# A change to a kernel

A Trainium2 kernel in raw Bass. Each change is traced through the code before it is run; then its result is given, and at the end why.

## The inputs

From the reference program:

~~~python
kernel_name = 'mk_xattn_ffn_d2_seqx_r8_412e62'
~~~

The reference program's inputs, by name, type and shape:

~~~text
x: float32 [8, 128, 256]
ctx_2048: float32 [8, 128, 256]
L0_xattn_encoding: float32 [2, 1, 1, 256, 8]
L0_xattn_Wq: float32 [128, 128]
L0_xattn_bq: float32 [128]
L0_xattn_Wk: float32 [128, 128]
L0_xattn_bk: float32 [128]
L0_xattn_Wv: float32 [128, 128]
L0_xattn_bv: float32 [128]
L0_xattn_Wm: float32 [128, 128]
L0_xattn_bm: float32 [128]
L0_ffn_router_weight: float32 [16, 256]
L0_ffn_e_bias: float32 [16]
L0_ffn_w_up: float32 [16, 256, 128]
L0_ffn_w_down: float32 [16, 128, 256]
L0_ffn_shared_up: float32 [256, 512]
L0_ffn_shared_down: float32 [512, 256]
L1_xattn_Wq: float32 [256, 256]
L1_xattn_Wk: float32 [256, 256]
L1_xattn_Wv: float32 [256, 256]
L1_ffn_W: float32 [256, 256]
L1_ffn_bias: float32 [256]
L1_ffn_rw1: float32 [64, 256]
L1_ffn_rb1: float32 [64]
L1_ffn_rw2: float32 [32, 64]
L1_ffn_rb2: float32 [32]
L1_ffn_A: float32 [16, 16, 256]
L1_ffn_B: float32 [16, 256, 16]
L1_ffn_gates: float32 [16]
~~~

## The kernel

This version passes the check below. Parts that the changes do not touch are left out, as marked.

~~~python
from contextlib import ExitStack
import numpy as np
import concourse.bass as bass
from concourse import mybir
F32 = mybir.dt.float32
BF16 = mybir.dt.bfloat16
I32 = mybir.dt.int32
ALU = mybir.AluOpType
ACT = mybir.ActivationFunctionType
AX_X = mybir.AxisListType.X
P = 128
NB = 8
D = 256
# ... lines 14 to 18 left out
ROWS = 64
# ... lines 20 to 22 left out
SETS = 3
PAIRS = 8
NE = 16
INTER = 128
SHARED = 512
NCH = NE + SHARED // INTER
TOK = NB * P
# ... lines 30 to 35 stand in the diff
    def then(self, ins):
        self.n += 1
        ins.then_inc(self.sem, 1)
        self.eng.wait_ge(self.sem, self.base + self.n)
    def enter(self, i, per):
        self.start, self.per, self.base, self.n = self.base + self.n, per, self.base + self.n + i * per, 0
    def leave(self, times):
        assert self.n == self.per, self.n
        self.base, self.n = self.start + times * self.per, 0
def build(nc, t, out):
    with ExitStack() as ctx:
        def sb(name, shape, dt=F32):
            return ctx.enter_context(nc.sbuf_tensor(name, shape, dt))
        def sem(name):
            return ctx.enter_context(nc.semaphore(name))
        psum = ctx.enter_context(nc.psum_tensor("psum", [P, 8, 512], F32))
        xall = sb("xall", [P, NB, D])
# ... lines 53 to 55 left out
        eye = sb("eye", [P, P])
        eye16 = sb("eye16", [P, P], BF16)
        ctx_all = sb("ctx_all", [P, NB, D])
        xn = [sb(f"xn{i}", [P, D]) for i in range(2)]
        stats = sb("stats", [P, NB, 6])
        mv = sb("mv", [P, NB, 2])
        rstd = sb("rstd", [P, NB])
# ... lines 63 to 66 left out
        qk = sb("qk", [P, 2, D])
        qk_rest = sb("qk_rest", [P, 2, D])
        parts = [sb(f"parts{i}", [P, 2, 3, D], BF16) for i in range(2)]
        qstk = [sb(f"qstk{i}", [P, PAIRS, D], BF16) for i in range(SETS)]
        kstk = [sb(f"kstk{i}", [P, PAIRS, D], BF16) for i in range(SETS)]
# ... lines 72 to 76 left out
        prob = [sb(f"prob{i}", [P, 2 * 512]) for i in range(3)]
# ... lines 78 to 84 left out
        wup = sb("wup", [P, 2, NCH, INTER])
        wdn = sb("wdn", [P, NCH, D])
        wr = sb("wr", [P, 2, NE])
        rows = sb("rows", [P, 4 * NE + D])
        xnT = sb("xnT", [P, 2, TOK])
        lgT = sb("lgT", [NE, TOK])
        sc = sb("sc", [P, NB, NE])
# ... lines 92 to 98 stand in the diff
        comb = sb("comb", [P, NB, NE])
        rel = [sb(f"rel{i}", [P, HALF]) for i in range(2)]
        act2 = [sb(f"act2{i}", [P, HALF]) for i in range(2)]
# ... lines 102 to 113 left out
        eh = sb("eh", [2 * RH, HALF // 2])
        zh = sb("zh", [2 * RH, HALF // 2])
# ... lines 116 to 121 stand in the diff
        eye_in = sem("eye_in")
        ctx_in = [sem(f"ctx_in{i}") for i in range(3)]
        ctx_rest = sem("ctx_rest")
        xn_ready = sem("xn_ready")
        misc_full = sem("misc_full")
        misc_free = sem("misc_free")
        st_full = sem("st_full")
# ... lines 129 to 140 left out
        parts_out = [sem(f"parts_out{i}") for i in range(SETS)]
# ... lines 142 to 152 left out
        w2_in = sem("w2_in")
        sig_ready = sem("sig_ready")
        h_full = sem("h_full")
        relu_done = sem("relu_done")
        a_done = sem("a_done")
        y_full = sem("y_full")
        y_free = sem("y_free")
# ... lines 160 to 165 left out
        delta_done = sem("delta_done")
# ... lines 167 to 172 stand in the diff
            return psum[:, 4 + (u % 3 if u < A_END else u % 2), :]
        def exp_buf(k):
# ... lines 175 to 180 stand in the diff
        MAXES.update({b: [[(b + 1, k + 2) if k < 6 else (b + 2, k - 6)] for k in range(8)] for b in range(1, 6)})
        MAXT = {0: {2: (0, 1), 8: (1, 0), 14: (1, 1)}, 7: {}}
        MAXT.update({b: {6: (b + 1, 0), 14: (b + 1, 1)} for b in range(1, 7)})
        def a_uses(b, spot):
# ... lines 185 to 198 left out
        PRO_AT, N_PRO = {}, 0
# ... lines 200 to 202 left out
        A_AT, A_END = {}, N_PRO
# ... lines 204 to 208 left out
        def first_use(start, uses, steps, flags, b):
            if isinstance(b, int):
                return start + sum(count(uses, steps, flags, x) for x in range(b))
            per = count(uses, steps, flags, 1)
            return start + count(uses, steps, flags, 0) - per + per * b
# ... lines 214 to 228 stand in the diff
                   (6, 6): ("dh", 0), (7, 3): ("dlg", 0)}
        def c_uses(spot, o, m, t, pqk, late):
            u = [("v",)] if m and spot == 0 else []
            u += [("qkT",)] if t and spot == 3 else []
# ... lines 233 to 249 left out
        def y_banks(y):
            return psum[:, 2:4, :] if y % 2 == 0 else psum[:, 6:8, :]
        def stack_rows(par, ten, half):
            return scr[par, ten].rearrange("(k r) n -> r k n", r=P)[:, 4 * half:4 * half + 4, :]
        def parts_count(b):
            return 96 * (b // SETS + 1) + 16 * (b % SETS == 0)
# ... lines 256 to 268 left out
        def _(sp):
# ... lines 270 to 290 left out
            def first_to_dram():
                src = parts[0]
# ... lines 293 to 346 left out
            for dst, name in ((wc[:], "wc"), (wd[:], "wd"), (wb[:], "wb"), (w1[:], "w1"), (w2[:], "w2"),
                              (nrb1[:, 0:1], "rb1")):
                sp.dma_start(dst, t[name]).then_inc(w2_in, 16)
# ... lines 350 to 354 left out
                write_parts(parts[b0 % 2], b0 % 2, parts_c[b0 % 2])
# ... lines 356 to 361 stand in the diff
                for half in range(2):
                    stack_c_from_dram(b, 0, half)
            def slot_c(b0, i, shape):
                b = b0 + 2 * i
                o, m, t2, pqk, late = c_flags(shape)
                if t2:
                    parts_c_to_dram(b0 + 2, i)
                    sp.wait_ge(st_full, NB * PAIRS + b * C_STEPS + 4)
# ... lines 370 to 376 left out
            for b in range(NB):
                sp.wait_ge(result, b + 1)
                sp.dma_start(out[b], xall[:, b, :]).then_inc(out_done, 16)
            sp.wait_ge(out_done, 16 * NB)
        @block.tensor
        def _(pe):
            def project(b, w, bank):
                src = xn[b % 2][:] if w == 0 else ctx_all[:, b, :]
# ... lines 385 to 460 left out
            def a_use(use, bank, u):
# ... lines 462 to 476 left out
                else:
# ... lines 478 to 482 left out
                    last.then_inc(misc_full, 1)
            for b in range(NB):
                for spot in range(2 * PAIRS):
# ... lines 486 to 494 left out
                    for use in a_uses(b, spot):
                        a_use(use, misc(A_AT[use]), A_AT[use])
            def transposes(blocks, bank):
                for n, blk in enumerate(blocks):
# ... lines 499 to 525 stand in the diff
                u = A_END + n
                pe.wait_ge(misc_free, u - 1 if n else u)
# ... lines 528 to 534 stand in the diff
                    up(0, 0)
                    up(0, 1)
                    down(0, 0)
                elif use[0] == "lgT":
# ... lines 539 to 544 left out
                    last.then_inc(misc_full, 1)
# ... lines 546 to 548 left out
                else:
                    pe.wait_ge(misc_free, u)
                    for b in range(NB):
# ... lines 552 to 563 stand in the diff
                    transposes([xn[n % 2][:, f * P:(f + 1) * P] for f in range(2)], bank)
                elif kind == "dh":
# ... lines 566 to 570 left out
                    last.then_inc(misc_full, 1)
                else:
# ... lines 573 to 575 left out
                    last.then_inc(misc_full, 1)
            def c_use(kind, b, par, bank, u):
                if kind == "xT":
                    pe.wait_ge(xn_ready, 2 * NB + b + 1)
                    transposes([xn[par][:, f * P:(f + 1) * P] for f in range(2)], bank)
                elif kind == "cT":
                    transposes([ctx_all[:, b, f * P:(f + 1) * P] for f in range(2)], bank)
                elif kind == "qk":
                    pe.wait_ge(misc_free, u)
                    for ten, src in enumerate((xT1, ctxT[par])):
                        for f in range(2):
                            last = nc.tensor.matmul(bank[:, ten * D:(ten + 1) * D], src[:, f, :],
                                                    wc[:, f, ten * D:(ten + 1) * D], start=(f == 0), stop=(f == 1))
                    last.then_inc(misc_full, 1)
                elif kind == "qkT":
                    transposes([qkn[:, ten, f * P:(f + 1) * P] for ten in range(2) for f in range(2)], bank)
                elif kind == "v":
                    for f in range(2):
                        last = nc.tensor.matmul(bank[:, 0:D], ctxT[par][:, f, :], wc[:, f, 2 * D:3 * D],
                                                start=(f == 0), stop=(f == 1))
                    last.then_inc(misc_full, 1)
                else:
                    pe.wait_ge(o3_ready, NB + b + 1)
                    transposes([o3[:, f * P:(f + 1) * P] for f in range(2)], bank)
            def scores_c(b, par, k, first=False):
                if not first:
                    pe.wait_ge(exp_done, NB * PAIRS + b * C_STEPS + k)
                for pp in range(2):
                    for ch in range(2):
                        for s in range(2):
                            at, rows = 2 * pp + ch, slice(ROWS * s, ROWS * s + ROWS)
# ... lines 607 to 610 left out
                last.then_inc(st_full, 1)
            def pv_c(b, par, k):
                pe.wait_ge(exp_done, NB * PAIRS + b * C_STEPS + k + 2)
# ... lines 614 to 616 left out
                for pp in range(2):
                    for j in range(4):
                        h = 4 * pp + j
                        at = 4 * (j % 2) + 2 * pp + j // 2
                        g = 2 * (k % 2) + pp
                        last = nc.tensor.matmul(pv_bank(k // 2)[32 * j:32 * j + 32, g * P:(g + 1) * P],
# ... lines 623 to 643 stand in the diff
                o, m, t2, pqk, late = flags = c_flags(shape)
                n = 0
                for spot in range(2 * C_STEPS):
# ... lines 647 to 678 left out
            def wide(b):
# ... lines 680 to 731 left out
        def _(act):
            def exps(b, k):
                act.wait_ge(st_full, b * PAIRS + k + 1)
                nc.scalar.activation(prob[(b * PAIRS + k) % 3][:], exp_buf(k).rearrange("p a n -> p (a n)"), ACT.Exp,
                                     scale=SCALE).then_inc(exp_done, 1)
            def first_parts(b):
                act.wait_ge(qk_ready, b + 2)
                if b >= 2:
                    act.wait_ge(parts_out[(b - 2) % SETS], parts_count(b - 2))
                nc.scalar.copy(parts[b % 2][:, :, 0, :], qk[:]).then_inc(hi_done, 1)
            def second_parts(b):
                act.wait_ge(rest_done, b + 1)
                nc.scalar.copy(parts[b % 2][:, :, 1, :], qk_rest[:]).then_inc(mid_done, 1)
            def take_values(b):
                u = A_AT["v+wm", b - 1]
                act.wait_ge(misc_full, u + 1)
# ... lines 748 to 753 left out
            act.dma_start(eye[:], t["eye"]).then_inc(eye_in, 16)
# ... lines 755 to 760 stand in the diff
                act.dma_start(wdn[:, e, :], t["wdn"][:, e, :]).then_inc(ffn_in, 16)
            first_parts(0)
            second_parts(0)
            act.wait_ge(parts_out[0], parts_count(0))
            for half in range(2):
                act.dma_start(kstk[0][:, 4 * half:4 * half + 4, :], stack_rows(0, 1, half)).then_inc(stack_in[0][half], 16)
# ... lines 767 to 771 left out
            for b in range(NB):
                for k in range(PAIRS):
# ... lines 774 to 779 stand in the diff
                        take_values(b + 1)
# ... lines 781 to 787 stand in the diff
                nc.scalar.activation(act2[n % 2][:], rel[n % 2][:], ACT.Square).then_inc(a_done, 1)
            for g in range(3):
                activate(0, g)
            u = A_END + B_USES.index(("lg",))
# ... lines 792 to 799 stand in the diff
            def first_parts_c(u, bank, par, gone):
                act.wait_ge(misc_full, u + 1)
                if gone is not None:
                    act.wait_ge(parts_c[par], gone * 96)
                nc.scalar.copy(parts[par][:, :, 0, :], bank.rearrange("p (t n) -> p t n", t=2)).then_inc(hi_done, 1)
# ... lines 805 to 823 stand in the diff
                                     ).then_inc(eh_done, 1)
# ... lines 825 to 827 left out
            def slot_c(b0, i, shape):
                b = b0 + 2 * i
                o, m, t2, pqk, late = flags = c_flags(shape)
                for k in range(C_STEPS):
                    act.wait_ge(st_full, NB * PAIRS + b * C_STEPS + k + 1)
# ... lines 833 to 865 left out
        def _(pool):
# ... lines 867 to 873 left out
            def third(b, par):
                pool.wait_ge(mid_done, b + 1)
                take_third(nc.gpsimd, par)
            def negate(ready, half):
# ... lines 878 to 880 left out
                steps.then(nc.gpsimd.tensor_tensor(m, zero, x, ALU.subtract))
                for q in range(2):
# ... lines 883 to 888 stand in the diff
            ones_of(nc.gpsimd, 1)
            nc.gpsimd.drain().then_inc(qk_ready, 1)
            def normalize(b):
                nc.gpsimd.tensor_scalar(xn[b % 2][:], xall[:, b, :], nmean[:, b:b + 1], rstd[:, b:b + 1],
                                        ALU.add, ALU.mult).then_inc(xn_ready, 1)
# ... lines 894 to 917 left out
            for b in range(NB):
# ... lines 919 to 922 left out
                if b + 3 < NB:
                    rotate(A_AT["k", b + 3] + 1)
                    rest(b + 3, (b + 3) % 2)
                    if b + 4 < NB:
                        pool.wait_ge(misc_free, PRO_AT["q", 2] + 1 if b == 0 else A_AT["q", b + 2] + 1)
                        normalize(b + 4)
                    third(b + 3, (b + 3) % 2)
# ... lines 930 to 936 stand in the diff
        def _(dve):
# ... lines 938 to 953 left out
            def norm_stats(first, n):
                for b in range(first, first + n):
                    last = nc.vector.bn_stats(stats[:, b, :], xall[:, b, :])
                steps.then(last)
                for b in range(first, first + n):
                    last = nc.vector.bn_aggr(mv[:, b, :], stats[:, b, :])
                steps.then(last)
                rsqrt(rstd[:, first:first + n], mv[:, first:first + n, 1], 1.0, LN_EPS, n)
# ... lines 962 to 967 stand in the diff
                        out=rope_ab[:, r, ten, :], in0=bank[:, r * D:(r + 1) * D],
                        scalar=cols[:, 2 * ten + r:2 * ten + r + 1], in1=rope[:, r, :], op0=ALU.add, op1=ALU.mult)
# ... lines 970 to 973 left out
            def row_max(pair, s, bank):
                half, p4 = pair // 4, pair % 4
                nc.vector.tensor_reduce(mx[:, half, :, 4 * s + p4:4 * s + p4 + 1],
                                        bank.rearrange("n (b m) -> n b m", b=2), AX_X, ALU.max).then_inc(misc_free, 1)
# ... lines 978 to 1035 left out
            def a_use(use, bank, u):
# ... lines 1037 to 1052 left out
                else:
# ... lines 1054 to 1057 left out
                    else:
                        nc.vector.drain().then_inc(misc_free, 1)
            for b in range(NB):
                for spot in range(2 * PAIRS):
                    if spot == 1 and b:
                        flip(b - 1)
                    if spot == 6 and b:
                        flip_back(b - 1)
                    for use in a_uses(b, spot):
# ... lines 1067 to 1074 stand in the diff
                nc.vector.memset(vt[i][:, :, :, 16:17], 1.0)
            def spread(small, big, n):
                return small.unsqueeze(2).broadcast_to((P, big, n))
# ... lines 1078 to 1091 left out
            for n, use in enumerate(B_USES):
                u = A_END + n
                dve.wait_ge(misc_full, u + 1)
                bank = misc(u)
                if use[0] == "xT":
# ... lines 1097 to 1110 stand in the diff
                elif use[0] == "lg":
                    dve.wait_ge(sig_ready, 1)
                    steps.then(nc.vector.tensor_scalar(sc[:], sc[:], 1.0, None, ALU.add))
# ... lines 1114 to 1127 left out
                    steps.then(nc.vector.tensor_tensor(gsum[:], g4[0], g4[1], ALU.add))
                    steps.then(nc.vector.tensor_tensor(
                        s4, s4, spread(gsum[:].rearrange("p b g -> p (b g)"), NB * 4, 4), ALU.mult))
# ... lines 1131 to 1170 stand in the diff
                                          ).then_inc(misc_free, 1)
                elif kind == "cT":
                    nc.vector.tensor_copy(ctxT[par][:], bank[:, 0:D].rearrange("p (f n) -> p f n", f=2)
                                          ).then_inc(misc_free, 1)
                elif kind == "qk":
                    dve.wait_ge(sq_done, b + 1)
                    steps.then(nc.vector.tensor_reduce(
                        ss[:].unsqueeze(2), sq[:].rearrange("n (h d) -> n h d", d=HD), AX_X, ALU.add))
                    rsqrt(rs[:], ss[:], 1.0 / HD, RMS_EPS, 64)
                    for ten in range(2):
                        last = nc.vector.tensor_tensor(
                            qkn[:, ten].rearrange("n (h d) -> n h d", d=HD),
                            bank[:, ten * D:(ten + 1) * D].rearrange("n (h d) -> n h d", d=HD),
                            rs[:, 32 * ten:32 * ten + 32].unsqueeze(2).broadcast_to((P, 32, HD)), ALU.mult)
                    last.then_inc(misc_free, 1)
                elif kind == "qkT":
                    dve.wait_ge(hi_done, NB + b + 1)
                    dve.wait_ge(lo_done, NB + b)
                    nc.vector.tensor_tensor(qk_rest[:], bank.rearrange("p (t n) -> p t n", t=2),
                                            parts[par][:, :, 0, :], ALU.subtract).then_inc(misc_free, 1)
                elif kind == "v":
                    nc.vector.tensor_copy(vt[par][:].rearrange("m a h r -> m (a h) r")[:, :, 8:16],
                                          bank[:, 0:D].rearrange("m (h d) -> m h d", d=HD)).then_inc(misc_free, 1)
                else:
                    nc.vector.tensor_tensor(rows_of(b), bank[:, 0:D], rows_of(b), ALU.add).then_inc(misc_free, 1)
            def divide_c(b, i):
# ... lines 1197 to 1201 left out
                steps.then(nc.vector.tensor_tensor(
                    o2[:, i * P:(i + 1) * P].rearrange("p (n g d) -> p g n d", n=4, d=HD),
                    cells[:, :, 0:HD].rearrange("p (g n) d -> p g n d", g=4),
# ... lines 1205 to 1221 stand in the diff
                                          bank[:, 0:D].rearrange("p (f n) -> p f n", f=2)).then_inc(misc_free, 1)
                    if n % 4 < 2:
                        normalize(n + 2, n % 2)
                elif kind == "dh":
# ... lines 1226 to 1229 left out
                    nc.vector.tensor_tensor(eh[:], eh[:], zh[:], ALU.mult).then_inc(misc_free, 1)
                else:
                    lg = sel_s[:, 0:4, :]
                    h0, h1 = hot[0][:, 0:4, :], hot[1][:, 0:4, :]
                    for q in range(2):
                        row = rows[:, (q + 1) * NE:(q + 2) * NE].unsqueeze(1).broadcast_to((P, 4, NE))
                        src = bank[:, 0:4 * NE].rearrange("p (b e) -> p b e", e=NE) if q == 0 else lg
# ... lines 1237 to 1340 left out
def layouts(inp):
# ... lines 1342 to 1351 left out
    wq, wk, wv, wm = (a[f"L0_xattn_W{x}"] for x in "qkvm")
# ... lines 1353 to 1362 left out
    up = a["L0_ffn_w_up"].reshape(NE, 2, P, INTER).transpose(2, 1, 0, 3)
# ... lines 1364 to 1398 left out
~~~

## The check

Each version is built for the chip and then run in the instruction-level simulator with its race detector on. The run must end, and the outputs must be finite and agree with the reference within bounds. A version can fail by a data race, a semaphore race, a deadlock, NaN or inf, wrong values, a read of memory that it has not written, or a refusal by the build. The simulator fills memory that was never written with NaN and refuses most reads of bytes that still belong to an earlier tile.

## Change 1, to the kernel above

~~~diff
--- before.py
+++ after.py
@@ -30,6 +30,9 @@
 HALF = TOK // 2
 RH = 64
 RSQRT_GUESS = 0x5F3759DF
+TILES = 2 * TOK // P + NE - 1
+TILE_PAIRS = (TILES + 1) // 2
+DEPTH = 3
 class Steps:
     def __init__(self, eng, sem):
         self.eng, self.sem, self.base, self.n = eng, sem, 0, 0
@@ -92,7 +95,21 @@
         sel_s = sb("sel_s", [P, NB, NE])
         pair_sum = sb("pair_sum", [P, NB * 4, 6])
         gsum = sb("gsum", [P, NB, 4])
-        hot = [sb(f"hot{i}", [P, NB, NE]) for i in range(2)]
+        hot_all = sb("hot_all", [P, 2, NB, NE])
+        hot = [hot_all[:, i] for i in range(2)]
+        hot16 = sb("hot16", [P, NB, NE], BF16)
+        before = sb("before", [P, P], BF16)
+        ones16 = sb("ones16", [P, P], BF16)
+        page_no = sb("page_no", [P, TILES, NE])
+        zero_row = sb("zero_row", [P, D])
+        pages = sb("pages", [P, 2, NE], I32)
+        page_end = sb("page_end", [P, NE + 1])
+        picked = sb("picked", [P, 2, NB, NE])
+        slot_f = sb("slot_f", [P, 2 * NB])
+        slots = sb("slots", [P, 2 * NB], I32)
+        weight = sb("weight", [P, 2, NB])
+        owner = sb("owner", [P, 2, TILES])
+        owner_i = sb("owner_i", [P, TILES], I32)
         hot_t = sb("hot_t", [P, NB, NE])
         top = [sb(f"top{i}", [P, NB]) for i in range(2)]
         top_i = sb("top_i", [P, NB])
@@ -116,6 +133,8 @@
         wxa = [sb(f"wxa{i}", [P, D]) for i in range(4)]
         wxaT = [sb(f"wxaT{i}", [P, 2, P]) for i in range(2)]
         scr = nc.dram_tensor("stack_scratch", (SETS, 2, P * 8, D), BF16, kind="Internal").ap()
+        sorted_x = nc.dram_tensor("sorted_x", (TILES * P, D), F32, kind="Internal").ap()
+        sorted_y = nc.dram_tensor("sorted_y", (TILES * P, D), F32, kind="Internal").ap()
         x_in = [sem(f"x_in{i}") for i in range(2)]
         w_in = sem("w_in")
         rope_in = sem("rope_in")
@@ -167,6 +186,21 @@
         result = sem("result")
         gap_done = sem("gap_done")
         egap_done = sem("egap_done")
+        const_ready = sem("const_ready")
+        zeros_out = sem("zeros_out")
+        owner_ready = sem("owner_ready")
+        scattered = sem("scattered")
+        tile_in = [sem(f"tile_in{i}") for i in range(DEPTH)]
+        t_full = sem("t_full")
+        t_done = sem("t_done")
+        u_full = sem("u_full")
+        w_done = sem("w_done")
+        r_done = sem("r_done")
+        s_done = sem("s_done")
+        d_full = sem("d_full")
+        y_out = sem("y_out")
+        y_stored = [sem(f"y_stored{i}") for i in range(DEPTH)]
+        gathered = [sem(f"gathered{i}") for i in range(NB)]
         dve_step = sem("dve_step")
         pool_step = sem("pool_step")
         def misc(u):
@@ -175,6 +209,29 @@
             return psum[:, 2 * (k % 2):2 * (k % 2) + 2, :]
         def pv_bank(i):
             return psum[:, 6 + i, :]
+        def ffn_x(b):
+            return (qstk if b < NB // 2 else kstk)[2][:].rearrange("p k n -> p (k n)").bitcast(F32)[
+                :, (b % 4) * D:(b % 4 + 1) * D]
+        def tile_x(n):
+            return prob[(n % DEPTH) // 2][:, (n % DEPTH % 2) * 2 * D:(n % DEPTH % 2 + 1) * 2 * D]
+        def tile_xT(n):
+            return xnT[:].rearrange("p f n -> p (f n)")[:, (n % 4) * 2 * D:(n % 4 + 1) * 2 * D]
+        def tile_y(n):
+            k = n % DEPTH + 1
+            return prob[1 + k // 2][:, (k % 2) * 2 * D:(k % 2 + 1) * 2 * D]
+        def tile_w(n, t_):
+            at = 2 * (n % 2) + t_
+            return qstk[0][:].rearrange("p k n -> p (k n)").bitcast(F32)[:, at * D:(at + 1) * D]
+        def gather_buf(b, k):
+            return wup[:].rearrange("p f e i -> p (f e i)")[:, (2 * b + k) * D:(2 * b + k + 1) * D]
+        def tiles_of(n):
+            return range(2 * n, min(2 * n + 2, TILES))
+        def pair_rows(dram, n):
+            return dram[2 * n * P:min(2 * n + 2, TILES) * P, :].rearrange("(t p) d -> p t d", p=P)
+        def used(buf, n):
+            return buf[:, 0:len(tiles_of(n)) * D]
+        def times_of(r, n):
+            return len([m for m in range(n) if m % DEPTH == r])
         MAXES = {0: [[(1, 0), (1, 1)], [(1, 2), (1, 3)], [(1, 4)], [(1, 5)], [(1, 6)], [(1, 7)], [(2, 0)], [(2, 1)]],
                  6: [[(7, k + 2)] if k < 6 else [] for k in range(8)],
                  7: [[]] * 8}
@@ -214,15 +271,13 @@
         CHUNK = NCH // 4
         FFN_IN = 16 * (2 * 4 + 2)
         B_EARLY = 6
-        B_USES = ([("xT", b) for b in range(B_EARLY)] + [("wm",), ("lgT", 0)]
-                  + [("xT", b) for b in range(B_EARLY, NB)] + [("lgT", 1), ("lg",)])
-        BLOCKS = list(range(NE, NCH)) + list(range(NE))
+        B_USES = ([("xT", b) for b in range(NB - 1)] + [("wm",), ("lgT", 0)]
+                  + [("xT", NB - 1), ("lgT", 1), ("lg",), ("rank",)])
         N_SHARED = NCH - NE
-        GROUPS = 1 + NE
         B_END = A_END + len(B_USES)
-        C_PRO = [("xT", 0), ("cT", 0), ("qk", 0), ("v", 0), ("qkT", 0), ("xT", 1), ("cT", 1), ("qk", 1), ("xT", 2),
+        C_PRO = [("cT", 0), ("cT", 1), ("v", 0), ("xT", 0), ("qk", 0), ("xT", 1), ("qkT", 0), ("qk", 1), ("xT", 2),
                  ("qkT", 1), ("cT", 2), ("qk", 2)]
-        C_AFTER = 4
+        C_CTX = 3
         C_STEPS = 4
         AHEAD = {"v": 1, "o": -1, "xT": 3, "cT": 3, "qk": 3, "qkT": 2}
         D_EARLY = {(5, 6): ("dxT", 0), (5, 7): ("dxT", 1), (6, 1): ("dxT", 2), (6, 2): ("dxT", 3),
@@ -356,6 +411,22 @@
             def stack_c_from_dram(b0, i, half):
                 sp.wait_ge(parts_c[b0 % 2], (b0 // 2 + i) * 96 + 96)
                 read_stack(b0 % 2, half, stack_c[b0 % 2][half])
+            def load_pair(n):
+                if n >= DEPTH:
+                    sp.wait_ge(t_full, n - DEPTH + 1)
+                sp.dma_start(used(tile_x(n), n).rearrange("p (t d) -> p t d", d=D), pair_rows(sorted_x, n)
+                             ).then_inc(tile_in[n % DEPTH], 16)
+            def store_pair(n):
+                sp.wait_ge(y_out, n + 1)
+                sp.dma_start(pair_rows(sorted_y, n), used(tile_y(n), n).rearrange("p (t d) -> p t d", d=D)
+                             ).then_inc(y_stored[n % DEPTH], 16)
+            sp.wait_ge(scattered, 16 * 2 * NB)
+            for n in range(DEPTH):
+                load_pair(n)
+            for n in range(TILE_PAIRS):
+                if n + DEPTH < TILE_PAIRS:
+                    load_pair(n + DEPTH)
+                store_pair(n)
             sp.wait_ge(st_full, NB * PAIRS)
             for b in range(2):
                 parts_c_to_dram(b, 0)
@@ -499,27 +570,24 @@
                     last = nc.tensor.transpose(bank[:, n * P:(n + 1) * P], blk, eye[:])
                 last.then_inc(misc_full, 1)
             def up(c, g):
-                n = c * NCH + g
+                n = c * N_SHARED + g
                 if n >= 2:
                     pe.wait_ge(relu_done, n - 1)
                 elif n == 0:
                     pe.wait_ge(misc_free, A_END + 4)
                 for f in range(2):
-                    last = nc.tensor.matmul(psum[:, n % 2, :], wup[:, f, BLOCKS[g], :],
+                    last = nc.tensor.matmul(psum[:, n % 2, :], wup[:, f, NE + g, :],
                                             xnT[:, f, c * HALF:(c + 1) * HALF], start=(f == 0), stop=(f == 1))
                 last.then_inc(h_full, 1)
             def down(c, g):
-                n = c * NCH + g
-                first, final = g == 0 or g >= N_SHARED, g >= N_SHARED - 1
-                y = c * GROUPS + max(0, g - N_SHARED + 1)
+                n = c * N_SHARED + g
                 pe.wait_ge(a_done, n + 1)
-                if first and y >= 2:
-                    pe.wait_ge(y_free, y - 1)
                 for j in range(4):
-                    last = nc.tensor.matmul(y_banks(y)[:, j // 2, (j % 2) * D:(j % 2 + 1) * D],
-                                            act2[n % 2][:, j * P:(j + 1) * P], wdn[:, BLOCKS[g], :],
-                                            start=(first and j % 2 == 0), stop=final, skip_group_check=True)
-                if final:
+                    last = nc.tensor.matmul(y_banks(c)[:, j // 2, (j % 2) * D:(j % 2 + 1) * D],
+                                            act2[n % 2][:, j * P:(j + 1) * P], wdn[:, NE + g, :],
+                                            start=(g == 0 and j % 2 == 0), stop=(g == N_SHARED - 1),
+                                            skip_group_check=True)
+                if g == N_SHARED - 1:
                     last.then_inc(y_full, 1)
             pe.wait_ge(ffn_in, FFN_IN)
             for n, use in enumerate(B_USES):
@@ -528,7 +596,30 @@
                 bank = misc(u)
                 if use[0] == "xT":
                     pe.wait_ge(xn_ready, NB + use[1] + 1)
-                    transposes([xn[use[1] % 2][:, f * P:(f + 1) * P] for f in range(2)], bank)
+                    transposes([ffn_x(use[1])[:, f * P:(f + 1) * P] for f in range(2)], bank)
+                elif use[0] == "rank":
+                    up(0, 3)
+                    down(0, 2)
+                    up(1, 0)
+                    down(0, 3)
+                    up(1, 1)
+                    down(1, 0)
+                    up(1, 2)
+                    down(1, 1)
+                    pe.wait_ge(const_ready, 1)
+                    pe.wait_ge(misc_free, u)
+                    h16 = hot16[:].rearrange("p b e -> p (b e)")
+                    nc.tensor.matmul(bank[:, 0:P], before[:], h16, start=True, stop=False, skip_group_check=True)
+                    for s in range(1, NB):
+                        nc.tensor.matmul(bank[:, s * NE:P], ones16[:], h16[:, 0:P - s * NE], start=False,
+                                         stop=(s == NB - 1), skip_group_check=True)
+                    for b in range(NB):
+                        last = nc.tensor.matmul(bank[:, P:P + NE], ones16[:], hot16[:, b, :], start=(b == 0),
+                                                stop=(b == NB - 1), skip_group_check=True)
+                    last.then_inc(misc_full, 1)
+                    up(1, 3)
+                    down(1, 2)
+                    down(1, 3)
                 elif use[0] == "wm":
                     pe.wait_ge(o3_ready, NB)
                     output(bank[:, D:2 * D]).then_inc(misc_full, 1)
@@ -552,12 +643,6 @@
                         last = nc.tensor.transpose(bank[:, b * NE:(b + 1) * NE], lgT[:, b * P:(b + 1) * P],
                                                    eye[0:NE, 0:NE])
                     last.then_inc(misc_full, 1)
-            for g in range(2, NCH):
-                if g + 1 < NCH:
-                    up(0, g + 1)
-                else:
-                    up(1, 0)
-                down(0, g)
             def d_use(kind, n, bank):
                 if kind == "dxT":
                     pe.wait_ge(xn_ready, 3 * NB + n + 1)
@@ -623,21 +708,60 @@
                                                 v[:, 8 * k + h, 8:40], prob[k % 2][:, at * P:(at + 1) * P],
                                                 start=True, stop=True)
                 last.then_inc(pv_done, 1)
-            pe.wait_ge(w2_in, 16 * 6)
-            for g in range(NCH):
-                if g + 1 < NCH:
-                    up(1, g + 1)
-                down(1, g)
-                n = g - C_AFTER
-                if 0 <= n < len(C_PRO):
+            def turn(n):
+                pe.wait_ge(tile_in[n % DEPTH], 16 * times_of(n % DEPTH, n + 1))
+                if n >= 2:
+                    pe.wait_ge(t_done, n - 1)
+                for t_ in range(len(tiles_of(n))):
+                    for f in range(2):
+                        last = nc.tensor.transpose(psum[:, 6 + n % 2, (2 * t_ + f) * P:(2 * t_ + f + 1) * P],
+                                                   tile_x(n)[:, (2 * t_ + f) * P:(2 * t_ + f + 1) * P], eye[:])
+                last.then_inc(t_full, 1)
+            def tile_up(n):
+                pe.wait_ge(t_done, n + 1)
+                pe.wait_ge(w_done, n + 1)
+                if n >= 2:
+                    pe.wait_ge(r_done, n - 1)
+                for t_ in range(len(tiles_of(n))):
+                    for f in range(2):
+                        last = nc.tensor.matmul(psum[:, n % 2, t_ * P:(t_ + 1) * P],
+                                                tile_w(n, t_)[:, f * P:(f + 1) * P],
+                                                tile_xT(n)[:, (2 * t_ + f) * P:(2 * t_ + f + 1) * P],
+                                                start=(f == 0), stop=(f == 1))
+                last.then_inc(u_full, 1)
+            def tile_down(n, experts):
+                pe.wait_ge(s_done, n + 1)
+                if n >= 2:
+                    pe.wait_ge(y_out, n - 1)
+                for t_, tile in enumerate(tiles_of(n)):
+                    w = wdn[:, bass.ds(experts[tile], 1), :].rearrange("p o d -> p (o d)")
+                    last = nc.tensor.matmul(psum[:, 2 + n % 2, t_ * D:(t_ + 1) * D],
+                                            act2[n % 2][:, t_ * P:(t_ + 1) * P], w, start=True, stop=True)
+                last.then_inc(d_full, 1)
+            def c_pro(first, last):
+                for n in range(first, last):
                     kind, b = C_PRO[n]
                     u = B_END + n
                     pe.wait_ge(misc_free, u - 1)
                     c_use(kind, b, b % 2, misc(u), u)
+            pe.wait_ge(w2_in, 16 * 6)
+            c_pro(0, C_CTX)
+            pe.wait_ge(owner_ready, 1)
+            experts = [pe.value_load(owner_i[0:1, i:i + 1], min_val=0, max_val=NE - 1) for i in range(TILES)]
+            pe.wait_ge(y_free, 2)
+            pe.wait_ge(relu_done, 2 * N_SHARED)
+            for n in range(-2, TILE_PAIRS):
+                if n + 2 < TILE_PAIRS:
+                    turn(n + 2)
+                if 0 <= n + 1 < TILE_PAIRS:
+                    tile_up(n + 1)
+                if n >= 0:
+                    tile_down(n, experts)
+            c_pro(C_CTX, len(C_PRO))
             for half in range(2):
                 pe.wait_ge(stack_c[0][half], 32)
-            pe.wait_ge(relu_done, 2 * NCH)
-            pe.wait_ge(y_free, 2 * GROUPS)
+            pe.wait_ge(r_done, TILE_PAIRS)
+            pe.wait_ge(y_out, TILE_PAIRS)
             scores_c(0, 0, 0)
             def slot_c(b0, i, shape):
                 b = b0 + 2 * i
@@ -755,6 +879,9 @@
             act.dma_start(eye16[:], t["eye16"]).then_inc(eye_in, 16)
             act.dma_start(ctx_all[:, 2, :], t["ctx"][2]).then_inc(ctx_in[2], 16)
             act.drain().then_inc(exp_done, 1)
+            def zero_rows(first, n):
+                act.dma_start(sorted_x[first * P:(first + n) * P, :].rearrange("(t p) d -> p t d", p=P),
+                              zero_row[:].unsqueeze(1).broadcast_to((P, n, D))).then_inc(zeros_out, 16)
             def inner_weights(first):
                 e = slice(first, first + CHUNK)
                 act.dma_start(wup[:, :, e, :], t["wup"][:, :, e, :]).then_inc(ffn_in, 16)
@@ -774,6 +901,9 @@
                     exps(b, k)
                     if 1 <= b <= 4 and k == 1:
                         inner_weights(CHUNK * (b - 1))
+                    if b in (5, 6) and k in (1, 6):
+                        first = 16 * (b - 5) + 8 * (k // 6)
+                        zero_rows(first, min(8, TILES - first))
                     if b + 3 < NB and k == 4:
                         first_parts(b + 3)
                     if b + 1 < NB and k == 5:
@@ -781,7 +911,7 @@
                     if b + 3 < NB and k == 5:
                         second_parts(b + 3)
             def activate(c, g):
-                n = c * NCH + g
+                n = c * N_SHARED + g
                 act.wait_ge(h_full, n + 1)
                 nc.scalar.activation(rel[n % 2][:], psum[:, n % 2, :], ACT.Relu).then_inc(relu_done, 1)
                 act.wait_ge(relu_done, n + 1)
@@ -792,8 +922,26 @@
             act.wait_ge(misc_full, u + 1)
             nc.scalar.activation(sc[:].rearrange("p b e -> p (b e)"), misc(u)[:, 0:NB * NE],
                                  ACT.Exp, scale=-1.0).then_inc(sig_ready, 1)
-            for g in range(3, NCH):
-                activate(0, g)
+            for g in range(3, 2 * N_SHARED):
+                activate(g // N_SHARED, g % N_SHARED)
+            def take_weights(n):
+                if n >= 2:
+                    act.wait_ge(u_full, n - 1)
+                for t_, tile in enumerate(tiles_of(n)):
+                    w = wup[:, :, bass.ds(experts[tile], 1), :].rearrange("p f o i -> p f (o i)")
+                    last = nc.scalar.copy(tile_w(n, t_).rearrange("p (f i) -> p f i", f=2), w)
+                last.then_inc(w_done, 1)
+            act.wait_ge(owner_ready, 1)
+            experts = [act.value_load(owner_i[0:1, i:i + 1], min_val=0, max_val=NE - 1) for i in range(TILES)]
+            take_weights(0)
+            for n in range(TILE_PAIRS):
+                if n + 1 < TILE_PAIRS:
+                    take_weights(n + 1)
+                wide = len(tiles_of(n)) * P
+                act.wait_ge(u_full, n + 1)
+                nc.scalar.activation(rel[n % 2][:, 0:wide], psum[:, n % 2, 0:wide], ACT.Relu).then_inc(r_done, 1)
+                act.wait_ge(r_done, n + 1)
+                nc.scalar.activation(act2[n % 2][:, 0:wide], rel[n % 2][:, 0:wide], ACT.Square).then_inc(s_done, 1)
             def squares(b, u, bank):
                 act.wait_ge(misc_full, u + 1)
                 nc.scalar.activation(sq[:], bank, ACT.Square).then_inc(sq_done, 1)
@@ -805,19 +953,14 @@
             def second_parts_c(u, par):
                 act.wait_ge(misc_free, u + 1)
                 nc.scalar.copy(parts[par][:, :, 1, :], qk_rest[:]).then_inc(mid_done, 1)
-            for g in range(NCH):
-                activate(1, g)
-                n = g - 1 - C_AFTER
-                if 0 <= n < len(C_PRO) and C_PRO[n][0] in ("qk", "qkT"):
-                    kind, b = C_PRO[n]
-                    u = B_END + n
-                    if kind == "qk":
-                        squares(b, u, misc(u))
-                    else:
-                        act.wait_ge(parts_out[b % 2], parts_count(NB - 2 + b))
-                        first_parts_c(u, misc(u), b % 2, None)
-                if 0 < n <= len(C_PRO) and C_PRO[n - 1][0] == "qkT":
-                    second_parts_c(B_END + n - 1, C_PRO[n - 1][1] % 2)
+            for n, (kind, b) in enumerate(C_PRO):
+                u = B_END + n
+                if kind == "qk":
+                    squares(b, u, misc(u))
+                elif kind == "qkT":
+                    act.wait_ge(parts_out[b % 2], parts_count(NB - 2 + b))
+                    first_parts_c(u, misc(u), b % 2, None)
+                    second_parts_c(u, b % 2)
             def silu_exp(c, u):
                 act.wait_ge(misc_full, u + 1)
                 nc.scalar.activation(eh[:], misc(u)[:, 0:D], ACT.Exp, bias=nrb1[:, 1:2], scale=-1.0
@@ -883,6 +1026,7 @@
                     steps.then(nc.gpsimd.tensor_tensor(part[q], m, zero, ALU.add))
                     steps.then(nc.gpsimd.tensor_tensor(m, m, part[q], ALU.subtract))
                 nc.gpsimd.tensor_tensor(part[2], m, zero, ALU.add).then_inc(neg_done, 1)
+            nc.gpsimd.memset(zero_row[:], 0.0)
             nc.gpsimd.memset(zeros[:], 0.0).then_inc(init, 1)
             nc.gpsimd.memset(vt[1][:], 0.0).then_inc(init, 1)
             pool.wait_ge(init, 2)
@@ -930,7 +1074,35 @@
                 if b + 1 < NB:
                     negate_at(b + 1, 1)
             divide(NB - 1)
-            with pool.Fori(0, 4) as i:
+            nc.gpsimd.memset(ones16[:], 1.0)
+            nc.gpsimd.iota(page_no[:], [[1, TILES], [0, NE]], base=0, channel_multiplier=0,
+                           allow_small_or_imprecise_dtypes=True)
+            nc.gpsimd.drain().then_inc(const_ready, 1)
+            pool.wait_ge(const_ready, 1)
+            nc.gpsimd.affine_select(before[:], ones16[:], [[1, P]], ALU.is_gt, 0.0, base=0, channel_multiplier=-1
+                                    ).then_inc(const_ready, 1)
+            def row_of(k, b):
+                return bass.IndirectOffsetOnAxis(slots[:, k * NB + b:k * NB + b + 1], 0)
+            pool.wait_ge(zeros_out, 16 * 4)
+            pool.wait_ge(misc_free, A_END + B_USES.index(("rank",)) + 1)
+            for b in range(NB):
+                for k in range(2):
+                    nc.gpsimd.indirect_dma_start(sorted_x, row_of(k, b), ffn_x(b), None).then_inc(scattered, 16)
+            def gather(b):
+                for k in range(2):
+                    nc.gpsimd.indirect_dma_start(gather_buf(b, k), None, sorted_y, row_of(k, b)
+                                                 ).then_inc(gathered[b], 16)
+            for r in range(DEPTH):
+                pool.wait_ge(y_stored[r], 16 * times_of(r, TILE_PAIRS))
+            for b in range(4):
+                gather(b)
+            third(NB, 0)
+            for b in (4, 5):
+                gather(b)
+            third(NB + 1, 1)
+            for b in (6, 7):
+                gather(b)
+            with pool.Fori(1, 4) as i:
                 for par in range(2):
                     third(NB + 2 * i + par, par)
         @block.vector
@@ -962,6 +1134,9 @@
             def normalize(b, par):
                 nc.vector.tensor_scalar(xn[par][:], xall[:, b, :], mv[:, b, 0:1], rstd[:, b:b + 1] if isinstance(b, int)
                                         else rstd[:, bass.ds(b, 1)], ALU.subtract, ALU.mult).then_inc(xn_ready, 1)
+            def normalize_ffn(b):
+                nc.vector.tensor_scalar(ffn_x(b), xall[:, b, :], mv[:, b, 0:1], rstd[:, b:b + 1],
+                                        ALU.subtract, ALU.mult).then_inc(xn_ready, 1)
             def factors(ten, bank):
                 for r in range(2):
                     last = nc.vector.scalar_tensor_tensor(
@@ -1067,8 +1242,15 @@
                         a_use(use, misc(A_AT[use]), A_AT[use])
                     if spot == 2 and b == NB - 1:
                         norm_stats(0, B_EARLY)
+                        dve.wait_ge(st_full, (NB - 2) * PAIRS)
                         for early in range(2):
-                            normalize(early, early)
+                            normalize_ffn(early)
+                    if spot == 9 and b == NB - 1:
+                        for early in range(2, B_EARLY):
+                            normalize_ffn(early)
+                        dve.wait_ge(misc_free, A_AT["v+wm", b] + 1)
+                        norm_stats(B_EARLY, 1)
+                        normalize_ffn(B_EARLY)
             flip(NB - 1)
             flip_back(NB - 1)
             for i in range(2):
@@ -1097,14 +1279,11 @@
                     b = use[1]
                     nc.vector.tensor_copy(xnT[:, :, b * P:(b + 1) * P], bank[:, 0:D].rearrange("p (f n) -> p f n", f=2)
                                           ).then_inc(misc_free, 1)
-                    if b + 2 < B_EARLY:
-                        normalize(b + 2, b % 2)
                 elif use[0] == "wm":
                     add_output(NB - 1, bank).then_inc(misc_free, 1)
                     dve.wait_ge(misc_free, u + 1)
-                    norm_stats(B_EARLY, NB - B_EARLY)
-                    for b in range(B_EARLY, NB):
-                        normalize(b, b % 2)
+                    norm_stats(NB - 1, 1)
+                    normalize_ffn(NB - 1)
                 elif use[0] == "lgT":
                     nc.vector.tensor_copy(lgT[:, use[1] * HALF:(use[1] + 1) * HALF], bank[0:NE, :]
                                           ).then_inc(misc_free, 1)
@@ -1131,40 +1310,69 @@
                     pick(hot[0][:], top[0][:], sel_s[:], NB, NE)
                     drop(sel_s[:], hot[0][:])
                     pick(hot[1][:], top[0][:], sel_s[:], NB, NE)
-                    steps.then(nc.vector.tensor_tensor(comb[:], hot[0][:], hot[1][:], ALU.add))
-                    steps.then(nc.vector.tensor_tensor(comb[:], comb[:], sc[:], ALU.mult))
-                    steps.then(nc.vector.tensor_reduce(top[0][:].unsqueeze(2), comb[:], AX_X, ALU.add))
+                    nc.vector.tensor_tensor(hot16[:], hot[0][:], hot[1][:], ALU.add).then_inc(misc_free, 1)
+                else:
+                    ahead, count_ = bank[:, 0:P].rearrange("p (b e) -> p b e", e=NE), bank[:, P:P + NE]
+                    per = [P, 2, NB, NE]
+                    steps.then(nc.vector.tensor_scalar(pages[:, 0, :], count_, float(P - 1), None, ALU.add))
+                    steps.then(nc.vector.tensor_scalar(pages[:, 1, :], pages[:, 0, :], 7, None,
+                                                       ALU.logical_shift_right))
+                    nc.vector.memset(page_end[:, 0:1], 0.0)
+                    steps.then(nc.vector.tensor_tensor_scan(page_end[:, 1:NE + 1], pages[:, 1, :], pages[:, 1, :], 0.0,
+                                                            ALU.add, ALU.max))
+                    steps.then(nc.vector.scalar_tensor_tensor(
+                        out=hot_t[:], in0=page_end[:, 0:NE].unsqueeze(1).broadcast_to((P, NB, NE)), scalar=float(P),
+                        in1=ahead, op0=ALU.mult, op1=ALU.add))
+                    steps.then(nc.vector.tensor_tensor(picked[:], hot_all[:], hot_t[:].unsqueeze(1).broadcast_to(per),
+                                                       ALU.mult))
+                    steps.then(nc.vector.tensor_reduce(slot_f[:].unsqueeze(2),
+                                                       picked[:].rearrange("p k b e -> p (k b) e"), AX_X, ALU.add))
+                    nc.vector.tensor_copy(slots[:], slot_f[:]).then_inc(misc_free, 1)
+                    ends = page_end[0:1, 1:NE + 1].unsqueeze(1).broadcast_to((1, TILES, NE))
+                    lot = lgT[0:1, 0:TILES * NE].rearrange("p (t e) -> p t e", e=NE)
+                    steps.then(nc.vector.tensor_tensor(lot, page_no[0:1], ends, ALU.is_ge))
+                    steps.then(nc.vector.tensor_reduce(owner[0:1, 0, :].unsqueeze(2), lot, AX_X, ALU.add))
+                    nc.vector.tensor_scalar(owner_i[0:1, :], owner[0:1, 0, :], float(NE - 1), None, ALU.min
+                                            ).then_inc(owner_ready, 1)
+                    dve.wait_ge(misc_free, u + 1)
+                    steps.then(nc.vector.tensor_tensor(picked[:], hot_all[:], sc[:].unsqueeze(1).broadcast_to(per),
+                                                       ALU.mult))
+                    steps.then(nc.vector.tensor_reduce(weight[:].rearrange("p k b -> p (k b)").unsqueeze(2),
+                                                       picked[:].rearrange("p k b e -> p (k b) e"), AX_X, ALU.add))
+                    steps.then(nc.vector.tensor_tensor(top[0][:], weight[:, 0], weight[:, 1], ALU.add))
                     steps.then(nc.vector.tensor_scalar(top[0][:], top[0][:], 1e-20, None, ALU.add))
                     steps.then(nc.vector.reciprocal(top[1][:], top[0][:]))
-                    nc.vector.tensor_tensor(comb[:], comb[:], spread(top[1][:], NB, NE), ALU.mult
-                                            ).then_inc(misc_free, 1)
+                    steps.then(nc.vector.tensor_tensor(weight[:], weight[:],
+                                                       top[1][:].unsqueeze(1).broadcast_to((P, 2, NB)), ALU.mult))
             dve.wait_ge(w2_in, 16 * 6)
             steps.then(nc.vector.tensor_scalar(nrb1[:, 1:2], nrb1[:, 0:1], -1.0, None, ALU.mult))
-            dve.wait_ge(misc_free, B_END)
-            def add_group(c, g):
-                if g < N_SHARED - 1:
-                    return
-                y = c * GROUPS + g - N_SHARED + 1
-                dve.wait_ge(y_full, y + 1)
-                if y:
-                    dve.wait_ge(y_free, y)
+            def add_shared(c):
+                dve.wait_ge(y_full, c + 1)
                 for j in range(4):
                     b = 4 * c + j
-                    src = y_banks(y)[:, j // 2, (j % 2) * D:(j % 2 + 1) * D]
-                    if g < N_SHARED:
-                        last = nc.vector.tensor_tensor(xall[:, b, :], src, xall[:, b, :], ALU.add)
-                    else:
-                        e = BLOCKS[g]
+                    last = nc.vector.tensor_tensor(xall[:, b, :], y_banks(c)[:, j // 2, (j % 2) * D:(j % 2 + 1) * D],
+                                                   xall[:, b, :], ALU.add)
+                last.then_inc(y_free, 1)
+            def take_turned(n):
+                dve.wait_ge(t_full, n + 1)
+                nc.vector.tensor_copy(used(tile_xT(n), n), used(psum[:, 6 + n % 2, :], n)).then_inc(t_done, 1)
+            def take_tile_y(n):
+                dve.wait_ge(d_full, n + 1)
+                if n >= DEPTH:
+                    dve.wait_ge(y_stored[n % DEPTH], 16 * times_of(n % DEPTH, n))
+                nc.vector.tensor_copy(used(tile_y(n), n), used(psum[:, 2 + n % 2, :], n)).then_inc(y_out, 1)
+            def add_experts(first, n):
+                for b in range(first, first + n):
+                    dve.wait_ge(gathered[b], 32)
+                for k in range(2):
+                    for b in range(first, first + n):
                         last = nc.vector.scalar_tensor_tensor(
-                            out=xall[:, b, :], in0=src, scalar=comb[:, b, e:e + 1], in1=xall[:, b, :],
+                            out=xall[:, b, :], in0=gather_buf(b, k), scalar=weight[:, k, b:b + 1], in1=xall[:, b, :],
                             op0=ALU.mult, op1=ALU.add)
-                last.then_inc(y_free, 1)
-            for g in range(NCH):
-                add_group(0, g)
-            dve.wait_ge(y_free, GROUPS)
-            norm_stats(0, 4)
-            for b in range(2):
-                normalize(b, b)
+                    steps.then(last)
+            def attend_norm(first, n):
+                add_experts(first, n)
+                norm_stats(first, n)
             def c_use(kind, par, bank, b):
                 if kind == "xT":
                     nc.vector.tensor_copy(xT1[:], bank[:, 0:D].rearrange("p (f n) -> p f n", f=2)
@@ -1205,17 +1413,33 @@
                     den[:, 0:16].rearrange("p (g n) -> p g n", g=4).unsqueeze(3).broadcast_to((P, 4, 4, HD)), ALU.mult))
                 if i == 1:
                     nc.vector.transpose(o3[:], o2[:]).then_inc(o3_ready, 1)
-            for g in range(NCH):
-                add_group(1, g)
-                n = g - C_AFTER
-                if 0 <= n < len(C_PRO):
-                    kind, b = C_PRO[n]
-                    dve.wait_ge(misc_full, B_END + n + 1)
-                    c_use(kind, b % 2, misc(B_END + n), b)
-                    if kind == "xT" and b == 0:
-                        normalize(2, 0)
-            dve.wait_ge(y_free, 2 * GROUPS)
-            norm_stats(4, 4)
+            def c_pro(use):
+                n = C_PRO.index(use)
+                dve.wait_ge(misc_full, B_END + n + 1)
+                c_use(use[0], use[1] % 2, misc(B_END + n), use[1])
+            for c in range(2):
+                add_shared(c)
+            dve.wait_ge(y_free, 2)
+            for use in C_PRO[0:C_CTX]:
+                c_pro(use)
+            for n in range(TILE_PAIRS + 2):
+                if n < TILE_PAIRS:
+                    take_turned(n)
+                if n >= 2:
+                    take_tile_y(n - 2)
+            attend_norm(0, 1)
+            normalize(0, 0)
+            c_pro(("xT", 0))
+            attend_norm(1, 2)
+            normalize(1, 1)
+            normalize(2, 0)
+            c_pro(("qk", 0))
+            c_pro(("xT", 1))
+            c_pro(("qkT", 0))
+            attend_norm(3, 1)
+            for use in C_PRO[C_PRO.index(("qk", 1)):]:
+                c_pro(use)
+            attend_norm(4, 4)
             def d_use(kind, n, bank):
                 if kind == "dxT":
                     nc.vector.tensor_copy(xnT[:, :, n * P:(n + 1) * P],
~~~

### Trace

1. Hunks in order.
 - Constants: TILES = 2·1024/128 + 15 = 31, TILE_PAIRS = 16, DEPTH = 3.
 - New SBUF: `hot_all`, `hot16`, `before`, `ones16`, `page_no`, `zero_row`, `pages`, `slots`, `weight`, `owner_i` and others. New DRAM: `sorted_x`, `sorted_y`.
 - Semaphores: `const_ready`, `zeros_out`, `owner_ready`, `scattered`, `tile_in`, `t_full` … `gathered`.
 - Views: `ffn_x` (set 2 stacks), `tile_x`/`tile_y` (prob), `tile_xT` (xnT), `tile_w` (qstk[0]), `gather_buf` (wup).
 - B_USES gains `rank`; C_PRO is reordered.
 - SP: pair loads and stores.
 - PE: only shared blocks in `up`/`down`; the rank matmuls; `turn`, `tile_up`, `tile_down` on banks 6/7, 0/1, 2/3.
 - ACT: zero DMAs, `take_weights`, relu and square.
 - Pool: constants, scatters, gathers.
 - DVE: `normalize_ffn`, slot arithmetic, tile copies, weighted add.

2. Views. `tile_x` for n%3 = 0,1,2 is prob0 low, prob0 high, prob1 low. `tile_y` has k = 1,2,3: prob1 high, prob2 low, prob2 high. They are disjoint. `ffn_x` has 4·256 fp32 in a 4096-byte stack, exact. `gather_buf` needs 16·256 = 4096 of wup's 5120 fp32. `tile_xT` takes 4·512 of 2048. All fit.

3. Zero fill. `zero_rows` runs with first = 0, 8, 16, 24 and n = 8, 8, 8, 7: 31 tiles, four DMAs. Pool waits `zeros_out, 16 * 4` before scattering, the full count. The `zero_row` memset precedes a Pool drain that increments `qk_ready`; ACT waits on `qk_ready` in `first_parts`. Closed.

4. Is `ffn_x` written too early? Set 2 serves blocks 2 and 5. DVE runs `dve.wait_ge(st_full, (NB - 2) * PAIRS)` = 48, so the scores of blocks 0 to 5 are done. `xn_ready` for these rows counts 2 + 4 + 1 + 1 = 8. Closed.

5. Shared FFN. PE's printed order inside `rank` is up3, down2, up4, down3, up5, down4, up6, down5, the rank matmuls, then up7, down6, down7. The old loop resumed at up(0,3), down(0,2), so earlier ones are issued before. Each up(n) follows down(n-2), so `h_full` n+1 shows that act2[n%2] was read; the Trainium skill's TensorE page says matmuls complete in program order. down(0,3) needs `a_done` 4, which ACT reaches after `sig_ready`'s activation, itself fed by `lg`, already issued. No cycle.

6. Rank inputs. PE runs:
 `pe.wait_ge(const_ready, 1)`
 `pe.wait_ge(misc_free, u)`
 and then `nc.tensor.matmul(bank[:, 0:P], before[:], h16, ...)`. With u = A_END + 12, `misc_free` covers uses 0..11, so `hot16`, whose write carries the `lg` increment, is complete. Who writes `before`, and at which count? Pool's order is:
 `nc.gpsimd.memset(ones16[:], 1.0)`
 iota into `page_no`
 `nc.gpsimd.drain().then_inc(const_ready, 1)`
 `pool.wait_ge(const_ready, 1)`
 `nc.gpsimd.affine_select(before[:], ones16[:], ...).then_inc(const_ready, 1)`.
 The drain takes the semaphore from 0 to 1; the select takes it to 2 on completion. PE's threshold of 1 therefore covers `ones16` and `page_no` but not `before`, which the next instruction writes.

7. Does another path order the select before PE's read? Pool's following instructions are `pool.wait_ge(zeros_out, 64)` and `pool.wait_ge(misc_free, A_END + 12 + 1)`. The second waits for the result of the rank use itself, so no increment from Pool after the select can reach PE before the matmul. DVE's increment of use 11 rests on earlier work: the printed part of `lg` waits on `sig_ready`, and any wait in its left-out lines could see at most `const_ready`, a new name those unchanged lines do not use. Pool completes nothing else after the select before that point. The architecture page of the Trainium skill says engines run in parallel and are ordered only through semaphores. The read of `before` and its write are unordered in the dependency graph, though the select would usually land early in time.

8. Could the value wait be met differently? `const_ready` has just those two increments, the second issued after the first is observed. So the wait at 1 is met by the drain alone; this is an unordered memory access, not an ambiguous wait.

9. Tile pipeline. PE at n = -2 does turn0; at -1 turn1, up0; at 0 turn2 (needs `t_done` 1), up1, down0; at 15 only down15. DVE does turned0, turned1, turned2, y0 and so on. `take_turned(n+4)` overwrites the slot of n only after `t_full` n+5, whose transposes are issued after tile_up(n). Bank 6/7 reuse waits on `t_done`, bank 0/1 on `r_done`, bank 2/3 on `y_out`. First entry waits `y_free` 2 and `relu_done` 8. SP's load n+3 waits `t_full` n+1, then its store waits `y_out` n+1. No deadlock.

10. DMA counts. Each `tile_in` and `y_stored` slot has one DMA in flight, waited by `16 * times_of`. `gathered[b]` collects two, waited at the full 32. `scattered` waits 256. The gathers overwrite wup after all stores, which follow every `take_weights`. Closed.

11. C prologue. DVE's order 0,1,2, xT0, qk0, xT1, qkT0, qk1… matches C_PRO. `normalize(2, 0)` comes after `misc_full` of xT0. qkT1 needs `lo_done` NB+1, from `third(NB, 0)`, which stands after gathers 0..3 that depend only on `y_stored`. Closed.

12. Arithmetic. Count + 127 shifted by 7 gives pages. The scan gives ends, start·128 + rank gives the slot, and `owner_i` is clamped to 15. The values are right if `before` is complete. The SBUF total cannot be formed from the printed lines.

13. Weighing: the pipelines and counts close, but PE's `const_ready` threshold of 1 leaves `before[:]` unordered against Pool's `affine_select` on every schedule. The forecast is a data race on `before` at the rank matmul.

Verdict before the run: it fails with a data race (chance of passing: 6 in 100).

### Result

The version failed with a data race.

~~~text
RaceCondition: Single-core race (core 0)
READ(before) without proper synchronization with prior op WRITE(before) which is Pool instruction #151, but this READ is only synchronized with Pool instructions through #150.
Prior Instruction I-4669 :  PL TensorScalarAffineSelect wait:S[const_ready]>=1 out=[dt.bfloat16@before_set:[[128, 128], [1, 128]]] in=[R[Pool_zero], dt.bfloat16@ones16_set:[[128, 128], [1, 128]]] base=0 pattern=[[1, 128]] channel_multiplier=-1 compare_op=AluOpType.is_gt fill_value=nan  update:S[const_ready]++1
Current Instruction I-1691 :  PE Matmult wait:S[misc_free]>=182 out=[dt.float32@psum_set+2048:[[4096, 128], [1, 128]]] in=[dt.bfloat16@hot16_set:[[128, 128], [1, 128]], dt.bfloat16@before_set:[[128, 128], [1, 128]]] start_tensor_calc=True stop_tensor_calc=False tile_size=(128, 128) tile_position=(0, 0) 
~~~

## Trying a fix

Steps 6 and 7 found this fault: Pool instruction #151 is the `affine_select` that writes `before`, #150 the last one PE is ordered after, and I-1691 the first rank matmul. PE's wait must count both `const_ready` increments, so its threshold becomes 2.

~~~diff
--- before.py
+++ after.py
@@ -607,5 +607,5 @@
                     up(1, 2)
                     down(1, 1)
-                    pe.wait_ge(const_ready, 1)
+                    pe.wait_ge(const_ready, 2)
                     pe.wait_ge(misc_free, u)
                     h16 = hot16[:].rearrange("p b e -> p (b e)")
~~~

The second increment of `const_ready` is attached to the select, so a wait at 2 orders the write of `before` ahead of the matmul. Pool issues the select before it waits for the rank use, so no cycle arises. DVE's read of `page_no` stays ordered through PE's `misc_full`. No memory is added. The remaining risk is a second fault in the long tile pipeline, the indirect DMAs or the left-out lines, which the early stop hid. Chance of passing: 77 in 100.

The patched version passed the check.

The run confirms that the wait at 2 orders `before` ahead of the rank matmuls and that no second fault lay behind it in the simulator; the patched version was not run on a chip. The patch cures the fault. It holds PE only until the select that it needs, and gives up no part of the change. An increment on the `affine_select` alone would not serve, since that select itself waits for the drain's increment.

## Why change 1 failed

The deciding rule comes from the code and the message: a reader on another engine must be ordered after the instruction that writes its operand. Here `const_ready` is the only path, so the reader's threshold must include that instruction's increment. Before the change there was neither a `before` tile nor a rank matmul, so no older wait protected the pair.

A chip is exposed too: the Trainium skill's architecture page calls unsynced concurrent access to the same memory a real hazard. A late select would give wrong ranks and slots; whether the timing ever loses on a chip was not run.

The trace in hindsight. Step 6 decided it, by setting PE's threshold against the two increments. Step 7 then excluded later Pool events, correctly, since the next `misc_free` wait needs the rank use's own result; the message's `misc_free` value of 182 is that use's `u`, giving A_END = 170. Step 8's reading as a memory race agrees with the message.

Step 5 rested on left-out lines for the earlier `up` and `down` calls, step 7 for part of `lg`, and step 11 for `third` raising `lo_done`. The patched version shows that the tile pipeline, DMA counts and C prologue of steps 9 to 11 meet the check in the simulator.

To carry over. When several instructions of one engine increment one semaphore and write different operands, check that each consumer on another engine waits for the count reached by the write of its own operand, unless another path already orders it after that write.
